# A change to a kernel

A Trainium2 kernel in raw Bass. Each change is traced through the code before it is run; then its result is given, and at the end why.

## The inputs

From the reference program:

~~~python
kernel_name = 'mk_prb_d2_jaxref_r8_3534d8'
~~~

The reference program's inputs, by name, type and shape:

~~~text
L0_attn_inputs: float32 [8, 1024, 128]
L0_attn_key_param_tokens: float32 [512, 128]
L0_attn_value_param_tokens: float32 [512, 128]
L0_ffn_norm_scale: float32 [128]
L0_ffn_wg: float32 [128, 16]
L0_ffn_bg: float32 [16]
L0_ffn_w1: float32 [16, 128, 256]
L0_ffn_b1: float32 [16, 256]
L0_ffn_w2: float32 [16, 128, 128]
L0_ffn_b2: float32 [16, 128]
L1_attn_Wq: float32 [128, 128]
L1_attn_Wk: float32 [128, 128]
L1_attn_Wv: float32 [128, 128]
L1_attn_Wb: float32 [128, 4]
L1_attn_conv_q_w: float32 [128, 1, 4]
L1_attn_conv_k_w: float32 [128, 1, 4]
L1_attn_conv_v_w: float32 [128, 1, 4]
L1_attn_rms_w: float32 [32]
L1_attn_Wo: float32 [128, 128]
L1_ffn_w_gate: float32 [352, 128]
L1_ffn_w_up: float32 [352, 128]
L1_ffn_w_down: float32 [128, 352]
~~~

## The kernel

This version passes the check below. Parts that the changes do not touch are left out, as marked.

~~~python
import math
from contextlib import ExitStack
import numpy as np
import concourse.bass as bass
from concourse import mybir
F32 = mybir.dt.float32
F32R = mybir.dt.float32r
BF16 = mybir.dt.bfloat16
I32 = mybir.dt.int32
ALU = mybir.AluOpType
ACT = mybir.ActivationFunctionType
AX = mybir.AxisListType.X
P = 128
BATCH, SEQ, DIM = 8, 1024, 128
TOKENS = BATCH * SEQ
TILE = 512
SUBS = TILE // P
TILES = TOKENS // TILE
NSUB = TOKENS // P
PARAMS = 512
PC = PARAMS // P
EXPERTS, TOPK = 16, 4
LIMIT, ALPHA = 7.0, 1.702
GLU_LIMIT = LIMIT / (1.0 + math.exp(-ALPHA * LIMIT))
EPS = 1e-5
HEADS, HD = 4, 32
TAPS = 4
CH = 32
FFN = 352
FP4 = 16
FCH = [(0, 128), (128, 128), (256, 96)]
GROUP = 128
GROUPS = SEQ // GROUP
NCH = BATCH * GROUP // CH
EXPONENT = 0x7F800000
FP4_MAGIC = 1.5 * 2.0 ** 23 * 0.5
FP4_SHIFT = 2.0 ** 22
FP4_ONE = 1.0 + 2.0 ** -19
class Chain:
    def __init__(self, eng, sem, base):
        self.eng, self.sem, self.base, self.n = eng, sem, base, 0
    def step(self, ins):
        self.n += 1
        ins.then_inc(self.sem, 1)
        self.eng.wait_ge(self.sem, self.base + self.n)
def wait_free(eng, sem, t, per_tile, depth=2):
    if isinstance(t, int) and t < depth:
        return
    eng.wait_ge(sem, (t - (depth - 1)) * per_tile)
def wait_landed(eng, sems, t, u, per_tile):
    eng.wait_ge(sems[u], (t // 2 + 1) * per_tile)
def wait_sent(eng, sems, t, u, per_tile):
    if isinstance(t, int) and t < 2:
        return
    eng.wait_ge(sems[u], (t // 2) * per_tile)
def wait_before_product(pe, passed, sem, value):
    pe.wait_ge(sem, value)
    pe.sem_inc(passed, 1)
def sweep(eng, tiles, stages):
    most = max(lag for lag, _ in stages)
    first = most + 2 + (most % 2)
    def straight(s):
        for lag, stage in stages:
            if 0 <= s - lag < tiles:
                stage(s - lag, (s - lag) % 2)
    for s in range(first):
        straight(s)
    with eng.Fori(first // 2, tiles // 2) as i:
        for u in range(2):
            for lag, stage in stages:
                stage(2 * i + (u - lag), (u - lag) % 2)
    for s in range(tiles, tiles + most):
        straight(s)
FP4_STEPS = 8
def fp4(eng, chain, x, out, inv, scale, tmp, groups):
    blocks = "p (g k) -> p g k"
    spread = lambda a: a.unsqueeze(2).to_broadcast([a.shape[0], groups, FP4])
    v = lambda a: a.rearrange(blocks, k=FP4)
    chain.step(eng.tensor_reduce(scale, v(x), AX, ALU.max, apply_absolute_value=True))
    chain.step(eng.tensor_scalar(scale, scale, 1.0 / 6.0, 1e-12, ALU.mult, ALU.max))
    chain.step(eng.reciprocal(inv, scale))
    chain.step(eng.tensor_tensor(v(out), v(x), spread(inv), ALU.mult))
    chain.step(eng.tensor_scalar(tmp.bitcast(I32), out.bitcast(I32), EXPONENT, None, ALU.bitwise_and))
    chain.step(eng.tensor_scalar(tmp, tmp, 1.0, FP4_MAGIC, ALU.max, ALU.mult))
    chain.step(eng.tensor_tensor(out, out, tmp, ALU.add))
    chain.step(eng.tensor_tensor(out, out, tmp, ALU.subtract))
    return eng.tensor_tensor(v(out), v(out), spread(scale), ALU.mult)
FP4_SCALE_STEPS, FP4_ROUND_STEPS = 4, 2
def fp4_scale(eng, chain, x, out, inv, scale, groups):
    v = lambda a: a.rearrange("p (g k) -> p g k", k=FP4)
    chain.step(eng.tensor_reduce(scale, v(x), AX, ALU.max, apply_absolute_value=True))
    chain.step(eng.tensor_scalar(scale, scale, 1.0 / 6.0, 1e-12, ALU.mult, ALU.max))
    chain.step(eng.reciprocal(inv, scale))
    chain.step(eng.tensor_scalar(scale, scale, -1.0, None, ALU.mult))
    return eng.tensor_tensor(v(out), v(x), inv.unsqueeze(2).to_broadcast([inv.shape[0], groups, FP4]), ALU.mult)
def fp4_round(eng, chain, x, over, neg_scale, groups):
    v = x.rearrange("p (g k) -> p g k", k=FP4)
    chain.step(eng.scalar_tensor_tensor(x, over, FP4_SHIFT * FP4_ONE, x, ALU.add, ALU.add))
    chain.step(eng.scalar_tensor_tensor(x, over, FP4_SHIFT * FP4_ONE, x, ALU.add, ALU.subtract))
    return eng.tensor_tensor(v, v, neg_scale.unsqueeze(2).to_broadcast([neg_scale.shape[0], groups, FP4]), ALU.mult)
def broadcast_rows(ap, rows):
    return ap.rearrange("(a n) -> a n", a=1).to_broadcast([rows, ap.shape[0]])
def two_blocks_kernel(nc, x, key, value, norm_scale, wg, bg, w1, b1, w2, b2,
                      Wq, Wk, Wv, Wb, conv_q, conv_k, conv_v, rms_w, Wo, w_gate, w_up, w_down, out):
    with ExitStack() as ctx:
        def keep(name, shape, dt=F32):
            return ctx.enter_context(nc.sbuf_tensor(name, shape, dt))
        def scratch(name, shape, dt=F32):
            return nc.dram_tensor(name, shape, dt, kind="Internal").ap()
        w = dict(
# ... lines 111 to 115 left out
            gram_wg=keep("gram_wg", [P, DIM + EXPERTS]),
            bg=keep("bg_rows", [P, EXPERTS]),
            w1=keep("w1s", [P, EXPERTS, 2, DIM]),
            w2=keep("w2s", [P, EXPERTS, DIM]),
            b1=keep("b1s", [P, 2, EXPERTS]),
            b2=keep("b2s", [48, 3, DIM], BF16),
            sel=keep("sel", [48, EXPERTS, P], BF16),
# ... lines 123 to 142 left out
        with ExitStack() as front:
            def hold(name, shape, dt=F32):
                return front.enter_context(nc.sbuf_tensor(name, shape, dt))
            f = dict(
                xmT=hold("xmT", [P, TOKENS]),
                logits=hold("logits", [P, NSUB, EXPERTS]),
                top=hold("top", [P, NSUB, 8]),
# ... lines 150 to 159 left out
def setup_pass(nc, w, x, key, value, norm_scale, wg, bg, w1, b1, w2, b2,
               Wq, Wk, Wv, Wb, conv_q, conv_k, conv_v, rms_w, Wo, w_gate, w_up, w_down):
    with ExitStack() as ctx:
# ... lines 163 to 167 left out
        w1_raw = sb("w1_raw", [P, EXPERTS, 2 * DIM])
        b1_raw = sb("b1_raw", [EXPERTS, 2 * DIM])
# ... lines 170 to 172 left out
        wg_raw = sb("wg_raw", [P, EXPERTS])
# ... lines 174 to 191 left out
        chain_sem, turned, taken = sem("setup_chain"), sem("setup_turned"), sem("setup_taken")
# ... lines 193 to 202 left out
        def _(block):
# ... lines 204 to 219 left out
            def _(act):
                for i, m in enumerate((Wq, Wk, Wv)):
                    act.dma_start(qkv_raw[:, i, :], m).then_inc(act_loaded, 16)
                for i, m in enumerate((conv_q, conv_k, conv_v)):
# ... lines 224 to 231 left out
                for i, m in enumerate((w_gate, w_up)):
                    for c, (at, n) in enumerate(FCH):
# ... lines 234 to 239 left out
            def _(pool):
# ... lines 241 to 247 left out
                for r in range(3):
                    fill.step(pool.affine_select(out=w["sel"][:, :, :], in_=w["sel"][:, :, :], compare_op=ALU.not_equal,
                                       fill=1.0, base=-16 * r, pattern=[[-1, EXPERTS], [0, P]],
                                       channel_multiplier=1))
                for h in range(HEADS):
                    rows = slice(HD * h, HD * h + HD)
                    fill.step(pool.affine_select(out=w["upper"][rows, 0, :], in_=w["upper"][rows, 0, :],
                                       compare_op=ALU.is_gt, fill=0.0, base=0, pattern=[[1, CH]],
# ... lines 256 to 267 left out
            def _(dve):
# ... lines 269 to 275 left out
                chain.step(dve.tensor_scalar(diff[:, :], var[:, :], EPS, None, ALU.add))
                dve.tensor_copy(tmp[:, :], diff[:, :]).then_inc(to_root, 1)
                dve.wait_ge(rooted, 1)
                chain.step(dve.reciprocal(w["rs"][:, :], diff[:, :]))
                chain.step(dve.tensor_tensor(tmp[:, :], var[:, :], w["rs"][:, :], ALU.mult))
                chain.step(dve.tensor_tensor(tmp[:, :], tmp[:, :], w["rs"][:, :], ALU.mult))
                dve.tensor_scalar(tmp[:, :], tmp[:, :], EPS, None, ALU.add).then_inc(to_root, 1)
                dve.wait_ge(rooted, 2)
                chain.step(dve.reciprocal(var[:, :], diff[:, :]))
                chain.step(dve.tensor_tensor(w["rr"][:, :], var[:, :], w["rs"][:, :], ALU.mult))
                chain = Chain(dve, chain_sem, 0)
# ... lines 287 to 296 left out
                dve.tensor_copy(w["ident16"][:, :], w["ident"][:, :]).then_inc(chain_sem, 1)
                chain.n += 1
                for s in range(2):
                    dve.tensor_scalar(w["w1"][:, :, s, :], w1_split[:, :, s, :], scale_col[:, 0:1], None,
                                      ALU.mult).then_inc(chain_sem, 1)
                    chain.n += 1
                dve.tensor_scalar(w["gram_wg"][:, DIM:], wg_raw[:, :], scale_col[:, 0:1], None,
                                  ALU.mult).then_inc(chain_sem, 1)
                chain.n += 1
                chain.step(dve.tensor_copy(w["b2"][:, 0, :], b2_raw[:, :]))
                chain.step(dve.tensor_tensor(b2_rest[:, :], b2_raw[:, :], w["b2"][:, 0, :], ALU.subtract))
                chain.step(dve.tensor_copy(w["b2"][:, 1, :], b2_rest[:, :]))
                chain.step(dve.tensor_tensor(b2_rest[:, :], b2_rest[:, :], w["b2"][:, 1, :], ALU.subtract))
# ... lines 310 to 314 left out
                for c, (at, n) in enumerate(FCH):
# ... lines 316 to 321 left out
                dve.tensor_copy(w["b1"][:, 0, :], ps[2][:, 0:EXPERTS]).then_inc(taken, 1)
                dve.tensor_scalar(w["b1"][:, 1, :], ps[2][:, EXPERTS:2 * EXPERTS], 1.0, None,
                                  ALU.add).then_inc(taken, 1)
                dve.wait_ge(taken, 9)
            @block.tensor
            def _(pe):
# ... lines 328 to 330 left out
                for i in range(2):
                    for c, (at, n) in enumerate(FCH):
# ... lines 333 to 335 left out
                for c, (at, n) in enumerate(FCH):
# ... lines 337 to 347 left out
                for s in range(2):
                    mm = pe.transpose(ps[2][:, EXPERTS * s:EXPERTS * s + EXPERTS], b1_split[:, s, :],
                                      ident[0:EXPERTS, 0:EXPERTS])
# ... lines 351 to 356 left out
def variance(dve, chain, st, mean, var, diff, tmp):
    me, m2e, mo, m2o = (st[:, :, k] for k in (1, 2, 4, 5))
    chain.step(dve.tensor_tensor(mean[:, :], me, mo, ALU.add))
    chain.step(dve.tensor_scalar(mean[:, :], mean[:, :], 0.5, None, ALU.mult))
    chain.step(dve.tensor_tensor(diff[:, :], me, mo, ALU.subtract))
    chain.step(dve.scalar_tensor_tensor(out=diff[:, :], in0=diff[:, :], scalar=0.25, in1=diff[:, :], op0=ALU.mult,
                                        op1=ALU.mult))
    chain.step(dve.tensor_tensor(tmp[:, :], m2e, m2o, ALU.add))
    chain.step(dve.scalar_tensor_tensor(out=var[:, :], in0=tmp[:, :], scalar=1.0 / DIM, in1=diff[:, :],
                                        op0=ALU.mult, op1=ALU.add))
def turn_pass(nc, w, f):
    with ExitStack() as ctx:
# ... lines 369 to 376 left out
        lg = [sb(f"lg{i}", [P, SUBS, EXPERTS]) for i in range(2)]
        top = [sb(f"top8_{i}", [P, SUBS, 8]) for i in range(2)]
# ... lines 379 to 389 left out
        chain_sem, pre, acc_done, lg_done = sem("turn_chain"), sem("turn_pre"), sem("acc_done"), sem("lg_done")
# ... lines 391 to 394 left out
        def _(block):
            @block.vector
            def _(dve):
                dve.tensor_scalar(one_rs[:, :], w["rs"][:, :], 1.0, None, ALU.add).then_inc(pre, 1)
# ... lines 399 to 401 left out
                def centre(t, u):
# ... lines 403 to 405 left out
                    for j in range(SUBS):
                        col = SUBS * t + j
                        dve.tensor_scalar(xm[u][:, j, :], acc[:, bass.ds(col, 1), :].rearrange("p a d -> p (a d)"),
                                          w["mean"][:, bass.ds(col, 1)], w["rr"][:, bass.ds(col, 1)],
                                          ALU.subtract, ALU.mult).then_inc(xm_ready, 1)
                def norms(t, u):
                    chain = Chain(dve, chain_sem, t * CHAIN)
# ... lines 413 to 415 left out
                    z = zl[u][:, :, 0:2 * (DIM + EXPERTS)].rearrange("p a (b k) -> p a b k", b=2)
                    for a in range(2):
# ... lines 418 to 420 left out
                        dve.tensor_tensor(lg[u][:, 2 * a:2 * a + 2, :], z[:, a, :, DIM:],
                                          w["bg"][:, :].unsqueeze(1).to_broadcast([P, 2, EXPERTS]),
                                          ALU.add).then_inc(z_read, 1)
                    dve.wait_ge(z_read, 4 * (t + 1))
                    dve.tensor_reduce(l2[u][:, :], zx[u][:, :, :], AX, ALU.add).then_inc(l2_ready, 1)
                    for j in range(SUBS):
                        last = dve.max(top[u][:, j, :], lg[u][:, j, :])
                    chain.step(last)
                    dve.tensor_copy(f["logits"][:, bass.ds(SUBS * t, SUBS), :], lg[u][:, :, :]).then_inc(lg_done, 1)
                    chain.step(dve.tensor_copy(f["top"][:, bass.ds(SUBS * t, SUBS), :], top[u][:, :, :]))
                def scale(t, u):
                    chain = Chain(dve, scale_chain, t)
                    dve.wait_ge(rooted, t + 1)
                    chain.step(dve.reciprocal(inv[u][:, :], root[u][:, :]))
                    wait_free(dve, s_turned, t, 1)
                    dve.scalar_tensor_tensor(out=xs[u][:, :, :], in0=xm[u][:, :, :], scalar=float(PARAMS) ** 0.5,
                                             in1=inv[u][:, :].unsqueeze(2).to_broadcast([P, SUBS, DIM]),
                                             op0=ALU.mult, op1=ALU.mult).then_inc(xs_ready, 1)
                sweep(dve, TILES, [(0, centre), (1, norms), (1, scale)])
                dve.wait_ge(lg_done, TILES)
            @block.scalar
            def _(act):
# ... lines 443 to 463 left out
                sweep(act, TILES, [(2, keep_s), (0, keep_m), (0, static_copy), (1, take_root), (0, residual)])
                act.wait_ge(acc_done, NSUB)
                act.wait_ge(s_kept, TILES)
            @block.tensor
            def _(pe):
                def turn_m(t, u):
                    pe.wait_ge(xm_ready, (t + 1) * SUBS)
                    wait_free(pe, m_kept, t, 1)
                    wait_free(pe, m_static, t, 1)
                    for j in range(SUBS):
                        mm = pe.transpose(tr[u][:, P * j:P * j + P], xm[u][:, j, :], w["ident"][:, :])
                    mm.then_inc(m_turned, 1)
                def project_z(t, u):
                    pe.wait_ge(m_static, t + 1)
                    wait_free(pe, z_read, t, 4)
                    n = DIM + EXPERTS
                    for j in range(SUBS):
                        mm = pe.matmul(zl[u][:, j // 2, (j % 2) * n:(j % 2) * n + n], mT[u][:, P * j:P * j + P],
                                       w["gram_wg"][:, :], start=True, stop=True)
                    mm.then_inc(z_ready, 1)
                def turn_s(t, u):
                    pe.wait_ge(xs_ready, t + 1)
                    wait_free(pe, s_kept, t, 1)
                    for j in range(SUBS):
                        mm = pe.transpose(trs[u][:, P * j:P * j + P], xs[u][:, j, :], w["ident"][:, :])
                    mm.then_inc(s_turned, 1)
                sweep(pe, TILES, [(0, turn_m), (0, project_z), (1, turn_s)])
def tokens_pass(nc, w, f):
    with ExitStack() as ctx:
        def sb(name, shape, dt=F32):
            return ctx.enter_context(nc.sbuf_tensor(name, shape, dt))
        def sem(name):
            return ctx.enter_context(nc.semaphore(name))
        gel = [sb(f"gel{i}", [P, PC, TILE]) for i in range(2)]
        full = [P, NSUB, EXPERTS]
        above, ties, cum, cum2 = sb("above", full), sb("ties", full), sb("cum", full), sb("cum2", full)
        room = sb("room", [P, NSUB])
        parts = sb("parts", [P, NSUB, 48], BF16)
        part_tile = [sb(f"part_tile{i}", [P, SUBS, 48], BF16) for i in range(2)]
        ps_w = [ctx.enter_context(nc.psum_tensor(f"tok_w{i}", [P, TILE], F32)) for i in range(4)]
        ps_o = [ctx.enter_context(nc.psum_tensor(f"tok_o{i}", [P, SUBS, DIM], F32)) for i in range(2)]
        ps_g = [ctx.enter_context(nc.psum_tensor(f"tok_g{i}", [48, TILE], BF16)) for i in range(2)]
        scored, gelued, mixed, added = sem("scored"), sem("gelued"), sem("mixed"), sem("tok_added")
        chain_sem, exped, to_exp, parted = sem("gate_chain"), sem("gate_exped"), sem("gate_to_exp"), sem("parted")
        part_copied, g_turned, g_kept, passed = sem("part_copied"), sem("g_turned"), sem("g_kept"), sem("tok_passed")
        acc, logits, top = w["acc"], f["logits"], f["top"]
        @nc_block(nc)
        def _(block):
            @block.vector
            def _(dve):
# ... lines 514 to 546 stand in the diff
                       .then_inc(part_copied, 1)
                def keep_g(t, u):
                    dve.wait_ge(g_turned, t + 1)
                    dve.tensor_copy(f["gateT"][:, bass.ds(TILE * t, TILE)], ps_g[u][:, :]).then_inc(g_kept, 1)
                def add(t, u):
# ... lines 552 to 569 stand in the diff
                    for c in range(PC):
                        if not (isinstance(t, int) and t == 0):
                            pe.wait_ge(gelued, (t - 1) * PC + c + 1)
                        pe.matmul(ps_w[c][:, :], w["keyT"][:, P * c:P * c + P],
                                  f["xsT"][:, bass.ds(TILE * t, TILE)], start=True, stop=True).then_inc(scored, 1)
                def turn_gates(t, u):
                    wait_free(pe, g_kept, t, 1)
                    wait_before_product(pe, passed, part_copied, t + 1)
                    for j in range(SUBS):
                        mm = pe.transpose(ps_g[u][:, P * j:P * j + P], part_tile[u][:, j, :], w["ident16"][:, :])
                    mm.then_inc(g_turned, 1)
                def mix(t, u):
                    pe.wait_ge(gelued, (t + 1) * PC)
                    wait_free(pe, added, t, 1)
                    for j in range(SUBS):
                        for c in range(PC):
# ... lines 586 to 592 stand in the diff
            return ctx.enter_context(nc.sbuf_tensor(name, shape, dt))
        def sem(name):
            return ctx.enter_context(nc.semaphore(name))
        prod = [sb(f"prod{i}", [P, TILE]) for i in range(2)]
        b_raw = [sb(f"b_raw{i}", [P, TILE]) for i in range(2)]
        b_clip = [sb(f"b_clip{i}", [P, TILE]) for i in range(2)]
        glu_a = [sb(f"glu_a{i}", [P, TILE]) for i in range(2)]
        w1_hi = sb("w1_hi", [P, EXPERTS, 2, DIM], F32R)
        w1_lo = sb("w1_lo", [P, EXPERTS, 2, DIM], F32R)
        x_hi = [sb(f"x_hi{i}", [P, TILE], F32R) for i in range(2)]
        x_lo = [sb(f"x_lo{i}", [P, TILE], F32R) for i in range(2)]
        w1_hi_ready, w1_lo_ready = sem("w1_hi_ready"), sem("w1_lo_ready")
        x_hi_ready, x_lo_ready = sem("x_hi_ready"), sem("x_lo_ready")
        hid = [sb(f"hid{i}", [P, TILE]) for i in range(4)]
        gates = sb("gate_tile", [48, TILE], BF16)
        ps_a = [ctx.enter_context(nc.psum_tensor(f"moe_a{i}", [P, TILE], F32)) for i in range(2)]
        ps_b = [ctx.enter_context(nc.psum_tensor(f"moe_b{i}", [P, TILE], F32)) for i in range(2)]
        ps_g = [ctx.enter_context(nc.psum_tensor(f"moe_g{i}", [P, TILE], F32)) for i in range(2)]
        ps_y = ctx.enter_context(nc.psum_tensor("moe_y", [P, SUBS, DIM], F32))
        up_a, up_b, gate_up, passed = sem("up_a"), sem("up_b"), sem("gate_up"), sem("ex_passed")
        b_copied, b_cut, a_glu = sem("b_copied"), sem("b_cut"), sem("a_glu")
        multiplied, weighted, down, added = sem("multiplied"), sem("weighted"), sem("down"), sem("moe_added")
        gates_copied, biased, counted = sem("gates_copied"), sem("biased"), sem("moe_counted")
        acc = w["acc"]
        E = EXPERTS
        def before(t, e, k):
            if e >= k:
                return t, e - k
            return None if isinstance(t, int) and t == 0 else (t - 1, e - k + E)
        def tiles(step, tail, eng):
            def tile(t, u, more=True):
                for e in range(E):
                    step(t, u, e, more)
            tile(0, 0)
            tile(1, 1)
            with eng.Fori(1, TILES // 2 - 1) as i:
                for u in range(2):
                    tile(2 * i + u, u)
            tile(TILES - 2, 0)
            tile(TILES - 1, 1, False)
            tail()
        @nc_block(nc)
        def _(block):
            @block.tensor
            def _(pe):
                def up(t, parity, e):
# ... lines 639 to 646 left out
                    if isinstance(t, int) and t == 0:
# ... lines 648 to 660 left out
                def down_proj(t, e):
                    pe.wait_ge(weighted, t * E + e + 1)
                    if e == 0 and not (isinstance(t, int) and t == 0):
# ... lines 664 to 669 left out
                def bias(t):
                    pe.wait_ge(gates_copied, t + 1)
                    for j in range(SUBS):
                        for r in range(3):
                            mm = pe.matmul(ps_y[:, j, :], gates[:, P * j:P * j + P], w["b2"][:, r, :],
                                           start=False, stop=False, skip_group_check=True)
                    mm.then_inc(biased, 1)
                def step(t, parity, e, more):
                    up(t, parity, e)
                    if before(t, e, 3):
                        down_proj(*before(t, e, 3))
                    if before(t, e, 1):
                        gate(*before(t, e, 1))
                    if e == 8:
                        bias(t)
                def tail():
                    down_proj(TILES - 1, E - 3)
                    gate(TILES - 1, E - 1)
                    down_proj(TILES - 1, E - 2)
                    down_proj(TILES - 1, E - 1)
                tiles(step, tail, pe)
            @block.scalar
            def _(act):
                def split(e):
                    act.activation(w1_hi[:, e, :, :], w["w1"][:, e, :, :], ACT.Copy).then_inc(w1_hi_ready, 1)
                def split_tile(t, parity):
                    if not (isinstance(t, int) and t < 2):
# ... lines 697 to 699 left out
                def step(t, parity, e, more):
                    u = e % 2
                    n = t * E + e
                    if isinstance(t, int) and t == 0 and e + 2 < E:
                        split(e + 2)
                    if e == 9 and more:
                        split_tile(t + 1, 1 - parity)
                    act.wait_ge(up_a, n + 1)
                    if before(t, e, 2):
                        act.wait_ge(multiplied, n - 1)
                    act.activation(glu_a[u][:, :], ps_a[u][:, :], ACT.Gelu_apprx_sigmoid,
                                   bias=w["b1"][:, 0, e:e + 1]).then_inc(a_glu, 1)
                    act.wait_ge(up_b, n + 1)
                    if before(t, e, 2):
                        act.wait_ge(b_cut, n - 1)
                    act.activation(b_raw[u][:, :], ps_b[u][:, :], ACT.Identity, bias=w["b1"][:, 1, e:e + 1])\
                       .then_inc(b_copied, 1)
                    if e == 4:
                        if not (isinstance(t, int) and t == 0):
                            act.wait_ge(biased, t)
                        act.activation(gates[:, :], f["gateT"][:, bass.ds(TILE * t, TILE)], ACT.Copy)\
                           .then_inc(gates_copied, 1)
# ... lines 722 to 724 left out
                tiles(step, lambda: None, act)
            @block.vector
            def _(dve):
# ... lines 728 to 750 left out
                def add(t):
                    dve.wait_ge(down, (t + 1) * E)
                    row = acc[:, bass.ds(SUBS * t, SUBS), :]
                    dve.tensor_tensor(row, row, ps_y[:, :, :], ALU.add).then_inc(added, 1)
                def split(e):
                    dve.wait_ge(w1_hi_ready, e + 1)
                    dve.tensor_tensor(w1_lo[:, e, :, :], w["w1"][:, e, :, :], w1_hi[:, e, :, :], ALU.subtract)\
                       .then_inc(w1_lo_ready, 1)
                def split_tile(t, parity):
                    if not (isinstance(t, int) and t < 2):
                        dve.wait_ge(up_b, (t - 1) * E)
                    dve.wait_ge(x_hi_ready, t + 1)
                    dve.tensor_tensor(x_lo[parity][:, :], f["xmT"][:, bass.ds(TILE * t, TILE)], x_hi[parity][:, :],
                                      ALU.subtract).then_inc(x_lo_ready, 1)
# ... lines 765 to 770 left out
                def step(t, parity, e, more):
                    if isinstance(t, int) and t == 0 and e + 2 < E:
                        split(e + 2)
                    if e == 6 and not (isinstance(t, int) and t == 0):
                        count(t - 1)
                    if e == 11 and more:
                        split_tile(t + 1, 1 - parity)
                    if before(t, e, 1):
                        cut_b(*before(t, e, 1))
                    if before(t, e, 2):
                        weigh(*before(t, e, 2))
                    if before(t, e, 1):
                        multiply(*before(t, e, 1))
                    if e == 3 and not (isinstance(t, int) and t == 0):
                        add(t - 1)
                def tail():
                    cut_b(TILES - 1, E - 1)
                    weigh(TILES - 1, E - 2)
                    multiply(TILES - 1, E - 1)
                    weigh(TILES - 1, E - 1)
                    add(TILES - 1)
                    count(TILES - 1)
# ... lines 793 to 796 left out
                tiles(step, tail, dve)
def project_pass(nc, w, kept):
    with ExitStack() as ctx:
# ... lines 800 to 811 left out
        QG = TILE // FP4
# ... lines 813 to 826 left out
        chain_sem, to_root, rooted_all = sem("prj_chain"), sem("prj_to_root"), sem("prj_rooted")
# ... lines 828 to 837 left out
        def _(block):
# ... lines 839 to 843 left out
            def _(dve):
                chain = Chain(dve, chain_sem, 0)
                variance(dve, chain, w["st"], mean, var, diff, tmp)
                dve.tensor_scalar(tmp[:, :], var[:, :], EPS, None, ALU.add).then_inc(to_root, 1)
                dve.wait_ge(rooted_all, 1)
                chain.step(dve.reciprocal(rs[:, :], diff[:, :]))
# ... lines 850 to 852 left out
                spread = lambda a: a[:, :].unsqueeze(2).to_broadcast([P, QG, FP4])
                def quant_max(t, u):
                    dve.wait_ge(xn_ready, (t + 1) * SUBS)
                    if not (isinstance(t, int) and t == 0):
                        dve.wait_ge(xq_ready, t)
                    dve.tensor_reduce(q_scale[:, :], xn[u][:, :, :].rearrange(groups, k=FP4), AX, ALU.max,
# ... lines 859 to 863 left out
                def quant_invert(t, u):
                    dve.wait_ge(quant_chain, 4 * t + 2)
                    dve.reciprocal(q_inv[:, :], q_scale[:, :]).then_inc(quant_chain, 1)
                    dve.wait_ge(quant_chain, 4 * t + 3)
                    dve.tensor_scalar(q_scale[:, :], q_scale[:, :], -1.0, None, ALU.mult).then_inc(quant_chain, 1)
                def quant_divide(t, u):
                    dve.wait_ge(quant_chain, 4 * t + 3)
                    wait_free(dve, q_turned, t, 1)
                    dve.tensor_tensor(xq[u][:, :, :].rearrange(groups, k=FP4),
                                      xn[u][:, :, :].rearrange(groups, k=FP4), spread(q_inv), ALU.mult)\
                       .then_inc(xq_scaled, 1)
                def quant_add(t, u):
                    dve.wait_ge(q_over_ready, t + 1)
                    x = xq[u][:, :, :].rearrange(flat)
                    dve.scalar_tensor_tensor(x, q_over[:, :], FP4_SHIFT * FP4_ONE, x, ALU.add, ALU.add)\
                       .then_inc(round_chain, 1)
                def quant_subtract(t, u):
                    dve.wait_ge(round_chain, 2 * t + 1)
                    x = xq[u][:, :, :].rearrange(flat)
                    dve.scalar_tensor_tensor(x, q_over[:, :], FP4_SHIFT * FP4_ONE, x, ALU.add, ALU.subtract)\
                       .then_inc(round_chain, 1)
                def quant_multiply(t, u):
# ... lines 886 to 888 left out
                    dve.tensor_tensor(x, x, spread(q_scale), ALU.mult).then_inc(xq_ready, 1)
# ... lines 890 to 897 left out
                def heads_turn(t, u):
# ... lines 899 to 901 left out
                    if not (isinstance(t, int) and t == 0):
# ... lines 903 to 907 left out
                def heads_sum(k):
                    def stage(t, u):
                        dve.wait_ge(squared, 2 * t + k + 1)
                        dve.tensor_reduce(n2[:, NT * k:NT * k + NT], sq[k][:, :].rearrange("p (n d) -> p n d", d=HD),
                                          AX, ALU.add).then_inc(head_chain, 1)
                    return stage
                def heads_scale(t, u):
                    dve.wait_ge(head_chain, 6 * t + 2)
                    dve.tensor_scalar(n2[:, 0:NT], n2[:, 0:NT], float(HD), None, ALU.mult).then_inc(n2_ready, 1)
                def heads_invert(t, u):
                    dve.wait_ge(rooted, t + 1)
                    dve.reciprocal(inv[:, :], root[:, :]).then_inc(head_chain, 1)
# ... lines 920 to 933 left out
                sweep(dve, TILES, [(2, heads_turn), (0, quant_max), (2, heads_sum(0)),
# ... lines 935 to 938 left out
            def _(act):
# ... lines 940 to 952 left out
                def size(t, u):
                    act.wait_ge(xq_scaled, t + 1)
                    if not (isinstance(t, int) and t == 0):
# ... lines 956 to 976 left out
                def keep_past(t, u):
                    if u == 0:
                        act.wait_ge(nT_ready, t + 1)
                        if not (isinstance(t, int) and t == 0):
# ... lines 981 to 988 left out
                sweep(act, TILES, [(0, normalise), (2, square), (0, keep_n), (1, squash((0,))), (0, size), (1, squash((1,))), (1, squash((2, 3))), (2, norm), (0, keep_past), (0, keep_q)])
            @block.tensor
            def _(pe):
                def turn(t, u):
                    pe.wait_ge(xn_ready, (t + 1) * SUBS)
                    if not (isinstance(t, int) and t == 0):
# ... lines 995 to 998 left out
                def turn_q(t, u):
                    pe.wait_ge(xq_ready, t + 1)
                    if not (isinstance(t, int) and t == 0):
# ... lines 1002 to 1005 left out
                def convolve(t, u, which):
# ... lines 1007 to 1011 left out
                    for k in which:
                        if not (isinstance(t, int) and t == 0):
# ... lines 1014 to 1018 left out
                def betas(t, u):
                    if not (isinstance(t, int) and t == 0):
# ... lines 1021 to 1023 left out
                sweep(pe, TILES, [(1, lambda t, u: convolve(t, u, (0,))), (0, turn), (1, lambda t, u: convolve(t, u, (1, 2))), (1, betas), (0, turn_q)])
            @block.sync
            def _(sp):
# ... lines 1027 to 1035 left out
                sweep(sp, TILES, [(0, store_q), (2, store)])
                for u in range(2):
                    sp.wait_ge(q_stored[u], 16 * TILES // 2)
                    sp.wait_ge(stored[u], 48 * TILES // 2)
def delta_pass(nc, w, kept):
    with ExitStack() as ctx:
# ... lines 1042 to 1080 left out
        SOLVED = [2 * sum(len(pieces(i)) for i in range(j)) for j in range(CH)]
        SOLVE = SOLVED[CH - 1]
        def share_out(first):
            weight = [(1, 4, 1, 1)[k % 4] for k in range(2 * first, 4 * CG)]
# ... lines 1085 to 1098 left out
        def program(eng, step):
            for s in range(4):
                step(s, s % 2, True, s > 0)
            with eng.Fori(2, GROUPS // 2) as i:
# ... lines 1103 to 1106 left out
        def _(block):
            @block.sync
            def _(sp):
                def step(g, u, prepare, scan):
                    if prepare:
                        wide = "p (b c) t -> p b (c t)"
                        wait_free(sp, k_turned, g, 1)
                        sp.dma_start(k_in[u][:, :, :].rearrange(wide, c=CG), cols(kept["k"], g)).then_inc(loaded[u], 16)
                        wait_free(sp, read_s, g, STEPS)
                        for a in range(2):
                            sp.dma_start(kq_in[u][:, a, :, :].rearrange(wide, c=CG), cols(kept["kq"][:, a, :], g))\
                              .then_inc(loaded[u], 16)
                        wait_free(sp, rt_ready, g, STEPS)
                        sp.dma_start(v_in[u][:, :, :].rearrange(wide, c=CG), cols(kept["v"], g)).then_inc(loaded[u], 16)
# ... lines 1121 to 1133 left out
            def _(pe):
                def gram(g, u, quarters):
                    if quarters[0] == 0:
                        wait_landed(pe, loaded, g, u, 64)
                    for quarter in quarters:
                        if not (isinstance(g, int) and g == 0 and quarter < 2):
# ... lines 1140 to 1146 left out
                def scan(g, u, while_waiting):
                    for c in range(CG):
                        at = [g * STEPS + 2 * c + h for h in range(2)]
                        for h in range(2):
                            if isinstance(g, int) and g == 0 and c == 0:
# ... lines 1152 to 1181 left out
                def step(s, u, prepare, scan_too):
                    if not scan_too:
                        gram(s, u, range(4))
                        return
                    def while_waiting(place):
                        if prepare and place in GRAM_PLACES:
                            gram(s, u, GRAM_PLACES[place])
                    scan(s - 1, 1 - u, while_waiting)
                program(pe, step)
            @block.scalar
            def _(act):
                def step(s, u, prepare, scan_too):
                    g = s - 1
                    if prepare:
                        if not (isinstance(s, int) and s == 0):
                            act.wait_ge(t_ready, s)
                        act.activation(tinv[:, :, :], eye[:, :, :], ACT.Copy).then_inc(eyed, 1)
                    if scan_too:
                        wait_sent(act, o_stored, g, 1 - u, 16)
                        for c in range(CG):
                            at = [g * STEPS + 2 * c + h for h in range(2)]
                            for h in range(2):
                                act.wait_ge(mid_done, at[h] + 1)
                                if not (isinstance(g, int) and g == 0 and c == 0):
                                    act.wait_ge(out_done, at[h] - 1)
                                act.activation(mid[h][:, :, :], ps_m[h][:, :, :], ACT.Copy).then_inc(mid_ready, 1)
                            for h in range(2):
                                act.wait_ge(s_added, at[h] + 1)
                                chunks = o_buf[1 - u][:, :, :].rearrange("p (b c) t -> p b c t", c=CG)
                                act.activation(chunks[:, HB * h:HB * h + HB, c, :], ps_s[h][:, :, 32:64], ACT.Copy)\
                                   .then_inc(o_copied, 1)
                        act.wait_ge(o_copied, STEPS * s)
                        act.dma_start(cols(kept["o"], g),
                                      o_buf[1 - u][:, :, :].rearrange("p (b c) t -> p b (c t)", c=CG))\
                           .then_inc(o_stored[1 - u], 16)
# ... lines 1217 to 1219 left out
            def _(dve):
                def take_gram(s, u, quarters):
                    if quarters[0] == 0:
                        wait_free(dve, out_done, s, STEPS)
                        if not (isinstance(s, int) and s == 0):
                            dve.wait_ge(l_turned, s)
                    for quarter in quarters:
                        dve.wait_ge(grammed, 4 * s + quarter + 1)
                        part = slice(8 * quarter, 8 * quarter + 8)
                        for a, dst in ((0, lt[:, part, :]), (1, ak[u][:, 0, part, :])):
# ... lines 1230 to 1232 left out
                def turn_gram(s, u):
# ... lines 1234 to 1236 left out
                    if not (isinstance(s, int) and s == 0):
# ... lines 1238 to 1241 left out
                def eliminate(s, columns):
                    for j in columns:
                        m, parts, before = j + 1, pieces(j), SOLVE * s + SOLVED[j]
# ... lines 1245 to 1247 left out
                        for a, b in parts:
# ... lines 1249 to 1251 left out
                        for i, (a, b) in enumerate(parts):
                            dve.wait_ge(solve, before + i + 1)
                            dve.tensor_tensor(tinv[:, a:b, 0:m], tinv[:, a:b, 0:m], area(a, b), ALU.subtract)\
# ... lines 1255 to 1258 left out
                def residue(g, u, c, h):
                    at = g * STEPS + 2 * c + h
                    dve.wait_ge(read_s, at + 1)
                    if not (isinstance(g, int) and g == 0 and c == 0):
# ... lines 1263 to 1265 left out
                    dve.tensor_tensor(rT[h][:, :, :], v, ps_s[h][:, :, 0:32], ALU.subtract).then_inc(rt_ready, 1)
# ... lines 1267 to 1269 left out
                def update(g, c, h):
                    at = g * STEPS + 2 * c + h
                    dve.wait_ge(out_done, at + 1)
                    if isinstance(g, int) and g == 0 and c == 0:
# ... lines 1274 to 1276 left out
                    dve.tensor_tensor(S[h][:, :, :], S[h][:, :, :], ps_s[h][:, :, 64:96], ALU.add)\
# ... lines 1278 to 1281 left out
                def step(s, u, prepare, scan_too):
                    slots = 2 * CG
                    first = 1 if scan_too else 0
                    if prepare and not scan_too:
                        take_gram(s, u, range(4))
                        turn_gram(s, u)
                    todo = iter(share_out(first))
                    for i in range(slots):
                        for h in range(2):
                            if scan_too:
                                if i % 2 == 0:
                                    residue(s - 1, 1 - u, i // 2, h)
                                else:
                                    update(s - 1, i // 2, h)
                            if h == 1 and scan_too and prepare and i in GRAM_PLACES:
                                take_gram(s, u, GRAM_PLACES[i])
                                if i == first - 1:
                                    turn_gram(s, u)
                            if prepare and i >= first:
                                eliminate(s, next(todo))
                    if prepare:
                        dve.wait_ge(solve, SOLVE * (s + 1))
                    if prepare:
                        turn_t(s, u)
                program(dve, step)
def finish_pass(nc, w, kept, out):
    with ExitStack() as ctx:
# ... lines 1309 to 1347 left out
        def _(block):
# ... lines 1349 to 1352 left out
            def _(sp):
# ... lines 1354 to 1363 left out
                sweep(sp, TILES, [(0, load), (2, store)])
                for u in range(2):
                    sp.wait_ge(stored[u], 16 * TILES // 2)
            @block.tensor
            def _(pe):
                def up_proj(t, u, subtiles):
                    wait_landed(pe, x_loaded, t, u, 16)
                    for j in subtiles:
                        for a, read, done in ((0, silued, gate_up), (1, up_copied, up)):
                            if not (isinstance(t, int) and t == 0 and j < 2):
# ... lines 1374 to 1376 left out
                def turn_h(t, u):
                    pe.wait_ge(h_ready, 2 * (t + 1))
                    if not (isinstance(t, int) and t == 0):
                        pe.wait_ge(h_copied, 3 * t)
                    for c, (at, n) in enumerate(FCH):
# ... lines 1382 to 1385 left out
                def project(t, u):
                    pe.wait_ge(o_ready, t + 1)
                    pe.wait_ge(h_copied, 3 * (t + 1))
                    if not (isinstance(t, int) and t == 0):
                        pe.wait_ge(final, t)
                    for j in range(SUBS):
                        pe.matmul(ps_f[:, j, :], oN[u][:, P * j:P * j + P], w["wo"][:, :], start=True, stop=False)
                        for c, (at, n) in enumerate(FCH):
# ... lines 1394 to 1396 left out
                sweep(pe, TILES, [(2, turn_h), (0, lambda t, u: up_proj(t, u, (0, 1))), (2, project),
                                  (0, lambda t, u: up_proj(t, u, (2, 3)))])
            @block.scalar
            def _(act):
# ... lines 1401 to 1413 left out
                def copy_h(t, u):
                    for c, (at, n) in enumerate(FCH):
                        act.wait_ge(h_turned, 3 * t + c + 1)
                        if c == 0 and not (isinstance(t, int) and t == 0):
                            act.wait_ge(down, t)
                        act.activation(hT[c][0:n, :], ps_h[c][0:n, :], ACT.Copy).then_inc(h_copied, 1)
                def size_h(t, u):
                    for h in range(2):
                        act.wait_ge(h_scaled, 2 * t + h + 1)
                        if not (isinstance(t, int) and t == 0):
# ... lines 1424 to 1429 left out
                sweep(act, TILES, [(1, square_o), (2, copy_h), (1, root_o), (0, lambda t, u: silu(t, u, (0, 1))),
                                   (1, size_h), (0, lambda t, u: silu(t, u, (2, 3)))])
            @block.vector
            def _(dve):
                def turn_o(t, u):
                    wait_landed(dve, o_loaded, t, u, 16)
                    if not (isinstance(t, int) and t == 0):
                        dve.wait_ge(o_ready, t)
                    dve.transpose(rows[:, :], o_in[u][:, :]).then_inc(turned, 1)
                def sum_o(t, u):
                    dve.wait_ge(turned, t + 1)
                    dve.wait_ge(squared, t + 1)
                    dve.tensor_reduce(m2[:, :], sq[:, :].rearrange("p (n d) -> p n d", d=HD), AX, ALU.add)\
                       .then_inc(o_chain, 1)
                def mean_o(t, u):
                    dve.wait_ge(o_chain, 3 * t + 1)
                    dve.tensor_scalar(m2[:, :], m2[:, :], 1.0 / HD, EPS, ALU.mult, ALU.add).then_inc(m2_ready, 1)
                def invert_o(t, u):
                    dve.wait_ge(rooted, t + 1)
                    dve.reciprocal(inv[:, :], root[:, :]).then_inc(o_chain, 1)
# ... lines 1450 to 1465 left out
                spread = lambda a, h: a.rearrange("p (j g) -> p j g", j=SUBS)[:, 2 * h:2 * h + 2, :].unsqueeze(3)\
                                       .to_broadcast([P, 2, NB, FP4])
                def max_h(t, u):
                    dve.wait_ge(joined, t + 1)
                    if not (isinstance(t, int) and t == 0):
                        dve.wait_ge(h_ready, 2 * t)
                    dve.tensor_reduce(h_scale[:, :], flat(u).rearrange("p (g k) -> p g k", k=FP4), AX, ALU.max,
# ... lines 1473 to 1477 left out
                def invert_h(t, u):
                    dve.wait_ge(h_chain, 4 * t + 2)
                    dve.reciprocal(h_inv[:, :], h_scale[:, :]).then_inc(h_chain, 1)
# ... lines 1481 to 1483 left out
                def divide_h(h):
                    def stage(t, u):
                        dve.wait_ge(h_chain, 4 * t + 3)
                        x = half(hid[u], h).rearrange(groups, k=FP4)
                        dve.tensor_tensor(x, x, spread(h_inv[:, :], h), ALU.mult).then_inc(h_scaled, 1)
                    return stage
                def add_h(h):
                    def stage(t, u):
                        dve.wait_ge(h_over, 2 * t + h + 1)
                        x = half(hid[u], h)
                        dve.scalar_tensor_tensor(x, half(over, h), FP4_SHIFT * FP4_ONE, x, ALU.add, ALU.add)\
                           .then_inc(round_chain, 1)
                    return stage
                def subtract_h(h):
                    def stage(t, u):
                        dve.wait_ge(round_chain, 4 * t + 1 + h)
                        x = half(hid[u], h)
                        dve.scalar_tensor_tensor(x, half(over, h), FP4_SHIFT * FP4_ONE, x, ALU.add, ALU.subtract)\
                           .then_inc(round_chain, 1)
                    return stage
                def multiply_h(h):
                    def stage(t, u):
# ... lines 1506 to 1508 left out
                        dve.tensor_tensor(x, x, spread(h_scale[:, :], h), ALU.mult).then_inc(h_ready, 1)
                    return stage
                def finish(t, u):
                    dve.wait_ge(down, t + 1)
                    wait_sent(dve, stored, t, u, 16)
                    dve.tensor_tensor(result[u][:, :, :], acc[:, bass.ds(SUBS * t, SUBS), :], ps_f[:, :, :],
                                      ALU.add).then_inc(final, 1)
                sweep(dve, TILES, [(1, turn_o), (1, join), (1, sum_o), (1, max_h), (1, mean_o), (1, scale_h),
# ... lines 1517 to 1536 left out
~~~

## The check

Each version is built for the chip and then run in the instruction-level simulator with its race detector on. The run must end, and the outputs must be finite and agree with the reference within bounds. A version can fail by a data race, a semaphore race, a deadlock, NaN or inf, wrong values, a read of memory that it has not written, or a refusal by the build. The simulator fills memory that was never written with NaN and refuses most reads of bytes that still belong to an earlier tile.

## Change 1, to the kernel above

~~~diff
--- before.py
+++ after.py
@@ -514,33 +514,42 @@
                 chain = Chain(dve, chain_sem, 0)
                 spread = lambda a: a.unsqueeze(2).to_broadcast(full)
                 fourth = spread(top[:, :, TOPK - 1])
-                chain.step(dve.tensor_tensor(above[:, :, :], logits[:, :, :], fourth, ALU.is_gt))
-                chain.step(dve.tensor_tensor(ties[:, :, :], logits[:, :, :], fourth, ALU.is_equal))
-                chain.step(dve.tensor_reduce(room[:, :], above[:, :, :], AX, ALU.add))
-                chain.step(dve.tensor_scalar(room[:, :], room[:, :], -1.0, float(TOPK), ALU.mult, ALU.add))
-                a, b = ties, cum
-                for k in range(4):
-                    d = 1 << k
-                    dve.tensor_tensor(b[:, :, d:], a[:, :, d:], a[:, :, 0:EXPERTS - d], ALU.add)\
-                       .then_inc(chain_sem, 1)
-                    chain.n += 1
-                    chain.step(dve.tensor_copy(b[:, :, 0:d], a[:, :, 0:d]))
-                    a, b = b, (cum2 if b is cum else cum)
-                chain.step(dve.tensor_tensor(b[:, :, :], a[:, :, :], spread(room[:, :]), ALU.is_le))
-                chain.step(dve.tensor_tensor(ties[:, :, :], ties[:, :, :], b[:, :, :], ALU.mult))
-                chain.step(dve.tensor_tensor(above[:, :, :], above[:, :, :], ties[:, :, :], ALU.add))
-                dve.tensor_tensor(cum[:, :, :], logits[:, :, :], spread(top[:, :, 0]), ALU.subtract)\
-                   .then_inc(to_exp, 1)
-                dve.wait_ge(exped, 1)
-                chain.step(dve.tensor_tensor(cum2[:, :, :], cum2[:, :, :], above[:, :, :], ALU.mult))
-                chain.step(dve.tensor_reduce(room[:, :], cum2[:, :, :], AX, ALU.add))
-                chain.step(dve.reciprocal(room[:, :], room[:, :]))
-                chain.step(dve.tensor_tensor(cum2[:, :, :], cum2[:, :, :], spread(room[:, :]), ALU.mult))
-                for r in range(3):
-                    part = parts[:, :, 16 * r:16 * r + 16]
-                    chain.step(dve.tensor_copy(part, cum2[:, :, :]))
-                    if r < 2:
-                        chain.step(dve.tensor_tensor(cum2[:, :, :], cum2[:, :, :], part, ALU.subtract))
+                def find_fourth():
+                    chain.step(dve.tensor_tensor(above[:, :, :], logits[:, :, :], fourth, ALU.is_gt))
+                    chain.step(dve.tensor_tensor(ties[:, :, :], logits[:, :, :], fourth, ALU.is_equal))
+                    chain.step(dve.tensor_reduce(room[:, :], above[:, :, :], AX, ALU.add))
+                    chain.step(dve.tensor_scalar(room[:, :], room[:, :], -1.0, float(TOPK), ALU.mult, ALU.add))
+                def count_ties():
+                    a, b = ties, cum
+                    for k in range(4):
+                        d = 1 << k
+                        dve.tensor_tensor(b[:, :, d:], a[:, :, d:], a[:, :, 0:EXPERTS - d], ALU.add)\
+                           .then_inc(chain_sem, 1)
+                        chain.n += 1
+                        chain.step(dve.tensor_copy(b[:, :, 0:d], a[:, :, 0:d]))
+                        a, b = b, (cum2 if b is cum else cum)
+                def choose():
+                    rank, ranked = cum2, cum
+                    chain.step(dve.tensor_tensor(ranked[:, :, :], rank[:, :, :], spread(room[:, :]), ALU.is_le))
+                    chain.step(dve.tensor_tensor(ties[:, :, :], ties[:, :, :], ranked[:, :, :], ALU.mult))
+                    chain.step(dve.tensor_tensor(above[:, :, :], above[:, :, :], ties[:, :, :], ALU.add))
+                    dve.tensor_tensor(cum[:, :, :], logits[:, :, :], spread(top[:, :, 0]), ALU.subtract)\
+                       .then_inc(to_exp, 1)
+                def share():
+                    dve.wait_ge(exped, 1)
+                    chain.step(dve.tensor_tensor(cum2[:, :, :], cum2[:, :, :], above[:, :, :], ALU.mult))
+                    chain.step(dve.tensor_reduce(room[:, :], cum2[:, :, :], AX, ALU.add))
+                    chain.step(dve.reciprocal(room[:, :], room[:, :]))
+                    chain.step(dve.tensor_tensor(cum2[:, :, :], cum2[:, :, :], spread(room[:, :]), ALU.mult))
+                    for r in range(3):
+                        part = parts[:, :, 16 * r:16 * r + 16]
+                        chain.step(dve.tensor_copy(part, cum2[:, :, :]))
+                        if r < 2:
+                            chain.step(dve.tensor_tensor(cum2[:, :, :], cum2[:, :, :], part, ALU.subtract))
+                def gates(t, u):
+                    for tile, piece in enumerate((find_fourth, count_ties, choose, share)):
+                        if isinstance(t, int) and t == tile:
+                            piece()
                 def part_copy(t, u):
                     wait_free(dve, g_turned, t, 1)
                     dve.tensor_copy(part_tile[u][:, :, :], parts[:, bass.ds(SUBS * t, SUBS), :])\
@@ -552,18 +561,20 @@
                     dve.wait_ge(mixed, t + 1)
                     row = acc[:, bass.ds(SUBS * t, SUBS), :]
                     dve.tensor_tensor(row, row, ps_o[u][:, :, :], ALU.add).then_inc(added, 1)
-                sweep(dve, TILES, [(0, part_copy), (1, keep_g), (2, add)])
+                sweep(dve, TILES, [(0, gates), (4, part_copy), (5, keep_g), (2, add)])
                 dve.wait_ge(added, TILES)
             @block.scalar
             def _(act):
-                act.wait_ge(to_exp, 1)
-                act.activation(cum2[:, :, :], cum[:, :, :], ACT.Exp).then_inc(exped, 1)
+                def exponential(t, u):
+                    if isinstance(t, int) and t == 3:
+                        act.wait_ge(to_exp, 1)
+                        act.activation(cum2[:, :, :], cum[:, :, :], ACT.Exp).then_inc(exped, 1)
                 def gelu(t, u):
                     wait_free(act, mixed, t, 1)
                     for c in range(PC):
                         act.wait_ge(scored, t * PC + c + 1)
                         act.activation(gel[u][:, c, :], ps_w[c][:, :], ACT.Gelu).then_inc(gelued, 1)
-                sweep(act, TILES, [(0, gelu)])
+                sweep(act, TILES, [(0, exponential), (0, gelu)])
             @block.tensor
             def _(pe):
                 def score(t, u):
@@ -586,7 +597,7 @@
                             mm = pe.matmul(ps_o[u][:, j, :], gel[u][:, c, P * j:P * j + P], w["value"][:, c, :],
                                            start=(c == 0), stop=(c == PC - 1))
                     mm.then_inc(mixed, 1)
-                sweep(pe, TILES, [(0, score), (1, turn_gates), (1, mix)])
+                sweep(pe, TILES, [(0, score), (5, turn_gates), (1, mix)])
 def experts_pass(nc, w, f):
     with ExitStack() as ctx:
         def sb(name, shape, dt=F32):
~~~

### Trace

1. The diff, hunk by hunk.
 - Hunk 1 (vector): the straight-line gate code becomes `find_fourth`, `count_ties`, `choose`, `share`, called from a new stage `gates(t, u)` when t is the Python integer 0, 1, 2 or 3. It touches `above`, `ties`, `cum`, `cum2`, `room`, `parts`, and `chain_sem`, `to_exp`, `exped`.
 - Hunk 2a (vector): the sweep becomes `[(0, gates), (4, part_copy), (5, keep_g), (2, add)]`.
 - Hunk 2b (scalar): the wait on `to_exp` and the Exp move into `exponential(t, u)`, run only when t is the integer 3; the sweep becomes `[(0, exponential), (0, gelu)]`.
 - Hunk 3 (tensor): the lag of `turn_gates` goes from 1 to 5.

2. Constants. TOKENS = 8192, TILE = 512, so TILES = 16. `sweep` computes `first = most + 2 + (most % 2)`, emits `straight(s)` for s below `first`, then a `Fori(first // 2, tiles // 2)`, then a straight tail from 16 to 16 + most - 1. Inside the Fori t is `2 * i + (u - lag)` with a loop variable i, so it is not a Python int. `wait_free` draws the same distinction with `isinstance(t, int)`.

3. Vector sweep. Its lags are 0, 4, 5, 2, so most = 5 and first = 5 + 2 + 1 = 8. The straight trips are s = 0..7, so `gates` receives integers 0..7 and all four pieces are emitted: s=0 `find_fourth`, s=1 `count_ties`, s=2 `choose` then `add(0)`, s=3 `share` then `add(1)`, s=4 `part_copy(0)` and `add(2)`, s=5 `keep_g(0)`. In Fori(4, 8) `gates` sees a symbolic t and emits nothing. In the tail s = 16..20 the bound `0 <= s - lag < tiles` excludes lag 0. No piece is emitted twice.

4. Are the names in the split pieces right? In the old loop, a and b go ties/cum, cum/cum2, cum2/cum, cum/cum2, so after k=3 a is `cum2` and b is `cum`. The new `rank, ranked = cum2, cum` agrees. `chain` is a single object shared by the closures, so its count n runs on in emission order, and each piece's waits use the same running total. In `count_ties` the unwaited `tensor_tensor` and the stepped copy both count, so the step's wait covers both. Interleaved instructions (`add`) increment `added`, not `chain_sem`. The arithmetic is unchanged.

5. `choose` ends with `tensor_tensor(cum, logits, top[..., 0], subtract)` and `.then_inc(to_exp, 1)`, with no wait of its own. The last earlier reader of `cum` is the multiply into `ties`, which is a `chain.step`, so its completion has been waited for. `to_exp` therefore reaches 1 at s=2 on the vector queue. That part closes.

6. Scalar sweep. Its stages are `(0, exponential)` and `(0, gelu)`, so `most = max(0, 0) = 0` and `first = 0 + 2 + 0 = 2`. Straight trips are s = 0 and s = 1 only. Trip 0: `exponential(0)` fails `t == 3`; `gelu(0)` is emitted. Trip 1: `exponential(1)` fails; `gelu(1)` is emitted. Then `eng.Fori(1, 8)`: t = 2 * i + u, with i the loop variable, so `isinstance(t, int)` is false on every body copy. Tile 3 is the hardware trip i = 1, u = 1, but the Python test is made once when the body is traced and is false. The tail is `range(16, 16)`, which is empty.

7. So is the Exp ever emitted? It stands only inside `if isinstance(t, int) and t == 3`, and step 6 shows that the scalar sweep never passes integer 3. The vector sweep unrolls eight trips because of lag 5; the scalar sweep unrolls two. The instruction `act.activation(cum2, cum, ACT.Exp).then_inc(exped, 1)` is absent from the program.

8. Who else raises `exped`? It is created as `sem("gate_exped")` in this pass, and its only printed increment is the one on that activation. The Python scope is `tokens_pass`, whose lines are all printed or in the diff, and none increments it. `share` opens with `dve.wait_ge(exped, 1)`. With `exped` at 0 that wait can never pass.

9. What the other engines do from there.
 - Vector: it finishes s=2, including `add(0)`, which needs `mixed` >= 1. PE supplies that: `mix(0)` at PE s=1 needs `gelued` >= 4 from `gelu(0)`. So `added` reaches 1. At s=3 `share` comes first and the queue halts there; `add(1)` stands behind it.
 - PE: the sweep has most = 5, first = 8. `score(t)` at t=3 needs `gelued` up to 12, `mix(2)` at s=3 needs `added` >= 1, which holds. At s=4, `score(4)` needs `gelued` 13..16 from `gelu(3)`, whose `wait_free(act, mixed, t, 1)` needs `mixed` >= 2, supplied by `mix(1)`. Then `mix(3)` needs `added` >= 2, which `add(1)` would give. PE halts.
 - Scalar: `gelu(4)` needs `mixed` >= 3, which `mix(2)` gives, and `scored` 17..20, which `score(4)` gives. `gelu(5)` needs `mixed` >= 4 and halts.
 All three engines wait forever.

10. Could anything fail earlier? `parts` is read by `share` and by `part_copy(0)` at s=4, both behind the halted wait, and `part_tile` is read by `turn_gates(0)` at PE s=5, which is behind `mix(3)`, so no unwritten `parts` or `cum2` is read. `acc` is updated by `add(0)` only after `mixed` >= 1, which rides on the last matmul of that tile. `mix` writes `ps_o[u]` with two slots, guarded by `added`. The lag 5 for `turn_gates` matches `keep_g` at vector lag 5 and `part_copy` at lag 4: `keep_g(t)` waits on `g_turned`, PE issues `turn_gates(t)` in the same sweep trip, and `part_copy(t)` precedes by one trip, so no cycle would arise there by itself. No operand form is new: every changed instruction existed before with the same engine and memories. SBUF is unchanged.

11. Weighing. The one fault is certain on every schedule: the lost Exp leaves `exped` at 0 and the vector queue blocked at its fourth trip, after which PE and scalar run out of work. Everything executed before it is ordered as printed. The forecast is that the run never ends and the simulator reports a deadlock.

Verdict before the run: it deadlocks (chance of passing: 2 in 100).

### Result

The version deadlocked.

~~~text
DeadlockException: Deadlock detected!
simulate(): machine quiescent with 49 timeline(s) still parked — deadlock:
  core 0 I-1119: parked on SemWait { wait: SyncWait { sync_type: semaphore, id: 143, ant_name: Some("gate_exped"), wait_mode: sem_ge_imm, wait_value: Some(1), wait_reg: None }, receive_overhead_ns: 7 }
  core 0 I-14076: parked on SemWait { wait: SyncWait { sync_type: semaphore, id: 140, ant_name: Some("mixed"), wait_mode: sem_ge_reg, wait_value: None, wait_reg: Some("Activation_tmp_1280") }, receive_overhead_ns: 4 }
  core 0 I-1418: parked on SemWait { wait: SyncWait { sync_type: semaphore, id: 141, ant_name: Some("tok_added"), wait_mode: sem_ge_imm, wait_value: Some(2), wait_reg: None }, receive_overhead_ns: 29 }
[cut]
~~~

## Trying a fix

Steps 6 and 7 found it: I-1119 waits for `gate_exped` >= 1, but the scalar sweep passes only integers 0 and 1. `exponential` needs a lag that unrolls trip 3. Moving `keep_g` behind `add` also left `g_kept` without a closing wait.

~~~diff
--- before.py
+++ after.py
@@ -564,8 +564,9 @@
                 sweep(dve, TILES, [(0, gates), (4, part_copy), (5, keep_g), (2, add)])
                 dve.wait_ge(added, TILES)
+                dve.wait_ge(g_kept, TILES)
             @block.scalar
             def _(act):
                 def exponential(t, u):
-                    if isinstance(t, int) and t == 3:
+                    if isinstance(t, int) and t == 1:
                         act.wait_ge(to_exp, 1)
                         act.activation(cum2[:, :, :], cum[:, :, :], ACT.Exp).then_inc(exped, 1)
@@ -575,5 +576,5 @@
                         act.wait_ge(scored, t * PC + c + 1)
                         act.activation(gel[u][:, c, :], ps_w[c][:, :], ACT.Gelu).then_inc(gelued, 1)
-                sweep(act, TILES, [(0, exponential), (0, gelu)])
+                sweep(act, TILES, [(2, exponential), (0, gelu)])
             @block.tensor
             def _(pe):
~~~

With lag 2, `first` is 4, so `exponential` receives 1 at trip 3, once, ahead of `gelu(3)`. `choose` raises `to_exp` before `add(0)`, so no cycle forms. The closing wait counts 16 copies by `keep_g`, the last of them at vector trip 20, before the next pass reads `gateT`. The remaining risk is a semaphore race opened by the longer lags, which looks small because `part_copy`, `turn_gates` and `keep_g` keep their relative order. Chance of passing: 88 in 100.

The patched version passed the check.

The run confirms that the patched version ends and its outputs agree with the reference; it was not run on a chip. The patch cures the fault and keeps the change's placement: the Exp stands ahead of `gelu(3)`. That the closing wait on `g_kept` is needed is not proven. The kernel had no such wait before either; there `add(15)`, counted by the closing wait on `added`, was issued after `keep_g(15)`.

## Why change 1 failed

Python tests `isinstance(t, int)` while `sweep` traces the program, so a piece bound to one trip exists only where that engine's own lags unroll the trip. The rule comes from the code of `sweep`. Before the change the Exp and its increment stood ahead of the scalar sweep, outside any test, and were emitted whatever the lags. A chip would hang as well: the Trainium skill's page on debugging hangs lists unsatisfiable semaphore waits as a cause.

The trace in hindsight. The forecast was right. Steps 6 and 7 decided it, and step 9's stopping points for the vector engine and PE match the message; its `gelu(5)` is likely the parked register wait, whose value is not printed. The patched version bears out step 10's view of the lags 4 and 5 in the simulator, since it leaves them unchanged and passes. Step 10 did not look at the end of the block, where the change puts `keep_g(15)` behind `add(15)`.

To carry over. When an instruction is moved into a `sweep` stage guarded by `isinstance(t, int) and t == k`, work out the straight trips, those below `first` and those of the tail, for that engine's own lags, and check that the stage receives k in one of them as a Python integer, above all where another engine waits on its increment.
